# A change to a kernel

A Trainium2 kernel in Tile. Each change is traced through the code before it is run; then its result is given, and at the end why.

## The inputs

From the reference program:

~~~python
kernel_name = 'mk_seq_preln_d1_jaxref_r4_d8db09'
~~~

The reference program's inputs, by name, type and shape:

~~~text
L0_attn_x: float32 [8, 1024, 512]
L0_attn_W_to_kv: float32 [128, 512]
L0_attn_W_compress: float32 [64, 128]
L0_attn_ln_gamma: float32 [64]
L0_attn_ln_beta: float32 [64]
L0_attn_W_q_comp: float32 [64, 64]
L0_attn_W_kv_comp: float32 [128, 64]
L0_attn_W_comp2lat: float32 [128, 64]
L0_attn_W_out_res: float32 [512, 128]
L0_attn_b_out_res: float32 [512]
L0_ffn_W1: float32 [2048, 512]
L0_ffn_W2: float32 [512, 2048]
L0_ffn_W3: float32 [2048, 512]
~~~

## The kernel

This version passes the check below. Lines that stand in the diff are not repeated here, as marked.

~~~python
from contextlib import ExitStack
import numpy as np
import concourse.bass as bass
# ... lines 4 to 10 stand in the diff
AF = mybir.ActivationFunctionType
ALU = mybir.AluOpType
# ... lines 13 to 23 stand in the diff
    tc: tile.TileContext,
    x: bass.AP,
    wkv: bass.AP,
    wcT: bass.AP,
    wqkT: bass.AP,
    wv2: bass.AP,
    gam2: bass.AP,
    bet: bass.AP,
    wc2l: bass.AP,
    woutT: bass.AP,
    bout: bass.AP,
    w1t: bass.AP,
    w3t: bass.AP,
    w2t: bass.AP,
    cosd: bass.AP,
    sind: bass.AP,
    maskd: bass.AP,
    hadd: bass.AP,
    out: bass.AP,
):
# ... lines 44 to 310 stand in the diff
        OS = sp.tile([128, 512], F16, tag="QS", name=f"OS{g}", bufs=2)
# ... lines 312 to 427 stand in the diff
        0.133352146, 0.100000001, 0.0749894157, 0.0562341288, 0.0421696492, 0.0316227786,
        0.0237137359, 0.0177827943, 0.0133352149, 0.00999999978, 0.00749894232, 0.00562341325,
        0.00421696482, 0.00316227786, 0.00237137382, 0.00177827943, 0.00133352145, 0.00100000005,
        0.000749894185, 0.000562341302, 0.000421696488, 0.000316227786, 0.000237137385,
        0.00017782794, 0.00013335215], dtype=np.float32)
    fr = (inv[:, None] * np.arange(T, dtype=np.float32)[None, :]).astype(np.float32)
    fr = np.tile(fr.astype(np.float64), (4, 1))
    cos, sin = np.cos(fr).astype(np.float32), np.sin(fr).astype(np.float32)
    mask = np.where(np.arange(128)[None, :] > np.arange(128)[:, None],
                    np.float32(-1e37), np.float32(0)).astype(np.float32)
    h = np.ones((1, 1), np.float32)
    while h.shape[0] < 128:
        h = np.block([[h, h], [h, -h]])
    return cos, sin, mask, h.astype(np.float32)
def kernel(**inputs):
    import concourse.bacc as bacc
    from concourse.bass_utils import run_bass_kernel_spmd
    i = {k.replace("L0_", ""): np.asarray(v) for k, v in inputs.items()}
    wq, wkvc = i["attn_W_q_comp"], i["attn_W_kv_comp"]
    wk, wv = wkvc[0:64], wkvc[64:128]
    perm = np.r_[32:64, 0:32]
    plain = np.concatenate([wq, wk], 0).T
    rot = np.concatenate([wq[perm], wk[perm]], 0).T
    wqkT = np.stack([plain, rot], 1)
    gam = i["attn_ln_gamma"].reshape(64, 1)
    def blocks(w):
        return w.reshape(16, 128, 4, 128).transpose(0, 3, 2, 1).reshape(2048, 512)
    cos, sin, mask, had = _consts()
    arrs = {
        "x": i["attn_x"].reshape(8192, 512),
        "wkv": i["attn_W_to_kv"],
        "wcT": i["attn_W_compress"].T,
        "wqkT": np.concatenate([wqkT, wqkT], 0),
        "wv2": np.concatenate([wv, wv], 1),
        "gam2": np.concatenate([gam, gam], 0),
        "bet": i["attn_ln_beta"].reshape(64, 1),
        "wc2l": i["attn_W_comp2lat"],
        "woutT": i["attn_W_out_res"].T,
        "bout": i["attn_b_out_res"],
        "w1t": blocks(i["ffn_W1"]),
        "w3t": blocks(i["ffn_W3"]),
        "w2t": i["ffn_W2"].T,
        "cosd": cos,
        "sind": sin,
        "maskd": mask,
        "hadd": had,
    }
    arrs = {k: np.ascontiguousarray(v) for k, v in arrs.items()}
    nc = bacc.Bacc("TRN2", target_bir_lowering=False, num_devices=1, dynamic_dma_scratch_size=256)
    args = [nc.dram_tensor(k, v.shape, F32, kind="ExternalInput").ap() for k, v in arrs.items()]
    args.append(nc.dram_tensor("out", (8192, 512), F32, kind="ExternalOutput").ap())
    with tile.TileContext(nc) as tc:
        tile_latent_attn__then__fwht_ffn(tc, *args)
    r = run_bass_kernel_spmd(nc, [arrs], core_ids=[0])
    return r.results[0]["out"].reshape(8, 1024, 512)
~~~

## The check

Each version is built for the chip and then run in the instruction-level simulator with its race detector on. The run must end, and the outputs must be finite and agree with the reference within bounds. A version can fail by a data race, a semaphore race, a deadlock, NaN or inf, wrong values, a read of memory that it has not written, or a refusal by the build. The simulator fills memory that was never written with NaN and refuses most reads of bytes that still belong to an earlier tile. Tile gives a tile its slot at its first write; tiles of one tag take their slots in the order in which the code first writes them, while other ready work may be reordered; a deadlock over slots is found when the kernel is built. The race detector takes semaphore waits and drains, with what follows from them, as order. Queue order serves between TensorE's matmuls and transposes, except in the row-tile case below; on another engine it does not order a compute instruction's write after an earlier compute instruction's read, whatever the distance. It also counts as data races, when nothing orders them, two engines on one PSUM bank and 32-partition quadrant, reads included; two matmuls from different row tiles of one tiling mode into one bank and quadrant; and two Pool instructions in which different Q7 cores both read or both write the same 16 partitions, the cores being counted from each operand's start partition. A wait on an engine's compute instruction covers its earlier compute instructions. Most reads of SBUF or PSUM bytes last written under another tensor's name are refused, padding included.

## Change 1, to the kernel above

~~~diff
--- before.py
+++ after.py
@@ -4,7 +4,6 @@
 import concourse.tile as tile
 from concourse import bass_isa, mybir
 from concourse._compat import with_exitstack
-from concourse.masks import make_identity
 F16 = mybir.dt.float16
 F32 = mybir.dt.float32
 I32 = mybir.dt.int32
@@ -13,11 +12,17 @@
 AX = mybir.AxisListType
 T = 1024
 D = 512
-NG = 16
+NB = 8
+NCH = 2
+NP = 8
 EPS = 1e-5
-CW = 16.0
+CW = 64.0
 HK = 2.0 ** -22 / (CW * CW)
 NSC = 16.0
+PRODS = {
+    "P1": (0, 0), "P2": (1, 2), "P3": (6, 12), "P4": (2, 10),
+    "P5": (3, 4), "P6": (4, 6), "P7": (5, 8),
+}
 @with_exitstack
 def tile_latent_attn__then__fwht_ffn(
     ctx: ExitStack,
@@ -44,267 +49,314 @@
     nc = tc.nc
     V, S, G, PE = nc.vector, nc.scalar, nc.gpsimd, nc.tensor
     const = ctx.enter_context(tc.tile_pool(name="const", bufs=1))
-    wp = ctx.enter_context(tc.tile_pool(name="wp", bufs=1))
     sp = ctx.enter_context(tc.tile_pool(name="sp", bufs=1))
-    mm = ctx.enter_context(tc.tile_pool(name="mm", bufs=4, space=bass.MemoryType.PSUM))
-    at = ctx.enter_context(tc.tile_pool(name="at", bufs=4, space=bass.MemoryType.PSUM))
+    ps = ctx.enter_context(tc.tile_pool(name="ps", bufs=1, space=bass.MemoryType.PSUM))
+    dr = ctx.enter_context(tc.tile_pool(name="dr", bufs=1, space=bass.MemoryType.DRAM))
+    def bank(name, which="at", shape=(128, 512), dt=F32):
+        return ps.tile(list(shape), dt, tag=which, name=name, bufs={"mm": 5, "at": 3}[which])
     def ftile(name):
-        return sp.tile([128, 512], F32, tag="f", name=name, bufs=7)
+        return sp.tile([128, 512], F32, tag="f", name=name, bufs=6)
+    def gtile(name):
+        return sp.tile([128, 512], F32, tag="ft", name=name, bufs=9)
+    def tmp(shape, name, dt=F32):
+        return sp.tile(shape, dt, tag="hid", name=name, bufs=16)
     def stile(shape, name, dt=F32):
         return sp.tile(shape, dt, tag="s", name=name, bufs=24)
-    def load(shape, src, name, dt=F32, tmp=False):
-        t = sp.tile(shape, dt, tag="f", name=name, bufs=7) if tmp else const.tile(shape, dt, name=name)
+    def hilo(name):
+        return sp.tile([128, 2, 512], F16, tag="sp", name=name, bufs=4)
+    def load(shape, src, name, keep=False):
+        t = const.tile(shape, F32, name=name) if keep else tmp(shape, name)
         nc.sync.dma_start(t, src)
         return t
     xt = {}
-    def load_x(g):
-        for i in range(4):
-            r = g * 512 + i * 128
-            xt[g, i] = sp.tile([128, D], F32, tag="xy", name=f"x{g}_{i}", bufs=9)
-            nc.sync.dma_start(xt[g, i], x[r : r + 128, :])
-    load_x(0)
-    ident = const.tile([128, 128], F16, name="ident")
-    make_identity(nc, ident)
-    wkv_sb = load([128, D], wkv, "wkv_sb", tmp=True)
-    wcT_sb = load([128, 64], wcT, "wcT_sb", tmp=True)
-    wqkT_sb = load([128, 2, 128], wqkT, "wqkT_sb", tmp=True)
-    wv2_sb = load([64, 128], wv2, "wv2_sb", tmp=True)
+    def load_x(b, half):
+        for i in range(4 * half, 4 * half + 4):
+            r = b * T + i * 128
+            xt[b, i] = sp.tile([128, D], F32, tag="xy", name=f"x{b}_{i}", bufs=16)
+            nc.sync.dma_start(xt[b, i], x[r : r + 128, :])
+    load_x(0, 0)
+    wkv_sb = load([128, D], wkv, "wkv_sb")
+    wcT_sb = load([128, 64], wcT, "wcT_sb")
+    wqkT_sb = load([128, 2, 128], wqkT, "wqkT_sb")
+    wv2_sb = load([64, 128], wv2, "wv2_sb")
     gam_sb = load([128, 1], gam2, "gam_sb")
     bet_sb = load([64, 1], bet, "bet_sb")
-    wc2l_sb = load([128, 64], wc2l, "wc2l_sb", tmp=True)
-    cos_sb = load([128, T], cosd, "cos_sb")
-    sin_sb = load([128, T], sind, "sin_sb")
-    mask_sb = load([128, 128], maskd, "mask_sb")
-    had_sb = load([128, 128], hadd, "had_sb")
+    wc2l_sb = load([128, 64], wc2l, "wc2l_sb")
+    load_x(0, 1)
+    wo = load([128, D], woutT, "wo")
+    bo = load([128, D], bout.partition_broadcast(128), "bo")
+    cos_sb = load([128, T], cosd, "cos_sb", True)
+    sin_sb = load([128, T], sind, "sin_sb", True)
+    mask_sb = load([128, 128], maskd, "mask_sb", True)
+    had_sb = load([128, 128], hadd, "had_sb", True)
     nhalf = const.tile([128, 4], F32, name="nhalf")
     V.memset(nhalf, -0.5)
+    phalf = const.tile([128, 2], F32, name="phalf")
+    V.memset(phalf, 0.5)
     ones = const.tile([128, 1], F32, name="ones")
     V.memset(ones, 1.0)
-    def pow2_scale(mx, c, name, n=1):
+    def pow2_scale(mx, c, name, n=1, root=False):
         red = stile([128, n], f"{name}_red")
         G.partition_all_reduce(red, mx, 128, bass_isa.ReduceOp.max)
-        V.tensor_scalar(red, red, 2.0 ** -30, None, ALU.max)
+        V.tensor_scalar(red, red, 2.0 ** -60 if root else 2.0 ** -30, None, ALU.max)
+        if root:
+            G.tensor_tensor(red, red, phalf[:, 0:n], ALU.pow)
         e = stile([128, n], f"{name}_e")
         V.tensor_scalar(e.bitcast(I32), red.bitcast(I32), 0x7F800000, None, ALU.bitwise_and)
         s = stile([128, n], f"{name}_s")
         V.reciprocal(s, e)
-        if c != 1.0:
-            V.tensor_scalar(s, s, c, None, ALU.mult)
+        V.tensor_scalar(s, s, c, None, ALU.mult)
         return e, s
     def absmax(dst, src):
         V.tensor_reduce(dst, src, AX.X, ALU.max, apply_absolute_value=True)
-    psA = at.tile([128, 256], F32, tag="at", name="psA")
-    for k in range(4):
-        PE.matmul(psA[:, k * 64 : k * 64 + 64], wkv_sb[:, k * 128 : k * 128 + 128], wcT_sb,
-                  start=True, stop=True)
-    mA = stile([128, 1], "mA")
-    absmax(mA, psA)
-    _, sA = pow2_scale(mA, 2.0 ** 13, "sA")
-    aH = const.tile([128, 256], F16, name="aH")
-    aL = const.tile([128, 256], F16, name="aL")
-    S.activation(aH, psA, AF.Copy, scale=sA)
-    V.scalar_tensor_tensor(aL, psA, sA, aH, ALU.mult, ALU.subtract)
-    epc = const.tile([128, 1], F32, name="epc")
-    V.tensor_tensor(epc, sA, sA, ALU.mult)
-    V.tensor_scalar(epc, epc, EPS * 65536.0, None, ALU.mult)
-    wg = ftile("wg")
-    wgv = wg[:, 0:256].rearrange("p (a b) -> p a b", a=2)
-    V.tensor_scalar(wg[:, 0:256], wqkT_sb.rearrange("p a b -> p (a b)"), gam_sb, None, ALU.mult)
-    V.tensor_scalar(wgv[:, 1, 0:32], wgv[:, 1, 0:32], -1.0, None, ALU.mult)
-    V.tensor_scalar(wgv[:, 1, 64:96], wgv[:, 1, 64:96], -1.0, None, ALU.mult)
-    wab = ftile("wab")
-    V.tensor_scalar(wab[:, 0:128], wgv[:, 0, :], 0.0, None, ALU.max)
-    V.tensor_scalar(wab[:, 128:256], wgv[:, 0, :], 0.0, None, ALU.min)
-    V.tensor_tensor(wab[:, 0:128], wab[:, 0:128], wab[:, 128:256], ALU.subtract)
-    wrn = ftile("wrn")
-    wrv = wrn[:, 0:128]
-    V.tensor_copy(wrv, wqkT_sb[:, 1, :])
-    V.tensor_scalar(wrv[:, 0:32], wrv[:, 0:32], -1.0, None, ALU.mult)
-    V.tensor_scalar(wrv[:, 64:96], wrv[:, 64:96], -1.0, None, ALU.mult)
-    psB = at.tile([128, 4], F32, tag="at", name="psB")
-    PE.matmul(psB[:, 0:1], wqkT_sb[0:64, 0, :], bet_sb, start=True, stop=True)
-    PE.matmul(psB[:, 1:2], wrv[0:64, :], bet_sb, start=True, stop=True)
-    PE.matmul(psB[:, 2:3], wab[0:64, 0:128], ones[0:64], start=True, stop=True)
-    rb = stile([128, 4], "rb")
-    V.tensor_copy(rb[:, 0:3], psB[:, 0:3])
-    rbd = stile([128, 1], "rbd")
-    absmax(rbd, rb[:, 0:1])
-    V.scalar_tensor_tensor(rbd, rb[:, 2:3], 8.0, rbd, ALU.mult, ALU.add)
-    _, sQ = pow2_scale(rbd, 2.0 ** 13, "sQ")
-    qbias = const.tile([128, 2], F32, name="qbias")
-    V.tensor_scalar(qbias, rb[:, 0:2], sQ, None, ALU.mult)
-    kap = const.tile([128, 1], F32, name="kap")
-    V.reciprocal(kap, sQ)
-    V.tensor_tensor(kap, kap, kap, ALU.mult)
-    V.tensor_scalar(kap, kap, 0.125, None, ALU.mult)
-    wqs = ftile("wqs")
-    V.tensor_scalar(wqs[:, 0:256], wg[:, 0:256], sQ, 1.0 / NSC, ALU.mult, ALU.mult)
-    qwH = const.tile([128, 2, 128], F16, name="qwH")
-    qwL = const.tile([128, 2, 128], F16, name="qwL")
-    V.tensor_copy(qwH.rearrange("p a b -> p (a b)"), wqs[:, 0:256])
-    V.tensor_tensor(qwL.rearrange("p a b -> p (a b)"), wqs[:, 0:256],
-                    qwH.rearrange("p a b -> p (a b)"), ALU.subtract)
-    wo = ftile("wo")
-    nc.sync.dma_start(wo, woutT)
-    V.tensor_tensor(wo, wo, wkv_sb, ALU.add)
-    psY = at.tile([64, 512], F32, tag="at", name="psY")
-    PE.matmul(psY, wc2l_sb, wo, start=True, stop=True)
-    ysb = ftile("ysb")
-    S.copy(ysb[0:64, :], psY)
-    psM = at.tile([128, 512], F32, tag="at", name="psM")
-    PE.matmul(psM, wv2_sb, ysb[0:64, :], start=True, stop=True)
-    m0 = ftile("m0")
-    S.copy(m0[0:64, :], psM[0:64, :])
-    mg = ftile("mg")
-    V.tensor_scalar(mg, psM, gam_sb, None, ALU.mult)
-    mM = stile([128, 1], "mM")
-    absmax(mM, mg)
-    eM, sM = pow2_scale(mM, 2.0 ** 13, "sM")
-    moH = const.tile([128, 512], F16, name="moH")
-    moL = const.tile([128, 512], F16, name="moL")
-    S.activation(moH, mg, AF.Copy, scale=sM)
-    V.scalar_tensor_tensor(moL, mg, sM, moH, ALU.mult, ALU.subtract)
-    im4 = const.tile([128, 1], F32, name="im4")
-    V.tensor_scalar(im4, eM, 2.0 ** -15, None, ALU.mult)
-    betb = ftile("betb")
-    V.tensor_copy(betb[0:64, 0:128], bet_sb.broadcast_to([64, 128]))
-    psb = at.tile([128, 512], F32, tag="at", name="psb")
-    PE.matmul(psb, betb[0:64, 0:128], m0[0:64, :], start=True, stop=True)
-    bo = ftile("bo")
-    nc.sync.dma_start(bo, bout.partition_broadcast(128))
-    brow = const.tile([128, 512], F32, name="brow")
-    V.tensor_tensor(brow, psb, bo, ALU.add)
-    def ln_split_T(src, rs, mu, dst, nm):
-        z = ftile(f"z{nm}")
-        V.tensor_scalar(z, src, mu, rs, ALU.subtract, ALU.mult)
-        zs = sp.tile([128, 2, 512], F16, tag="sp", name=f"zs{nm}", bufs=2)
-        S.copy(zs[:, 0, :], z)
-        G.tensor_tensor(zs[:, 1, :], z, zs[:, 0, :], ALU.subtract)
-        pt = at.tile([128, 2, 4, 128], F16, tag="at", name=f"pt{nm}")
-        for hl in range(2):
-            for k in range(4):
-                PE.transpose(pt[:, hl, k, :], zs[:, hl, k * 128 : k * 128 + 128], ident)
-        V.tensor_copy(dst, pt)
+    def setup():
+        o = {}
+        psA = bank("psA", shape=(128, 256))
+        for k in range(4):
+            PE.matmul(psA[:, k * 64 : k * 64 + 64], wkv_sb[:, k * 128 : k * 128 + 128], wcT_sb,
+                      start=True, stop=True)
+        mA = stile([128, 1], "mA")
+        absmax(mA, psA)
+        _, sA = pow2_scale(mA, 2.0 ** 13, "sA")
+        o["aH"] = const.tile([128, 256], F16, name="aH")
+        o["aL"] = const.tile([128, 256], F16, name="aL")
+        S.activation(o["aH"], psA, AF.Copy, scale=sA)
+        V.scalar_tensor_tensor(o["aL"], psA, sA, o["aH"], ALU.mult, ALU.subtract)
+        epc = const.tile([128, 1], F32, name="epc")
+        V.tensor_tensor(epc, sA, sA, ALU.mult)
+        V.tensor_scalar(epc, epc, EPS * 65536.0, None, ALU.mult)
+        o["epc"] = epc
+        wg = tmp([128, 256], "wg")
+        wgv = wg.rearrange("p (a b) -> p a b", a=2)
+        wrv = tmp([128, 128], "wrv")
+        V.tensor_copy(wrv, wqkT_sb[:, 1, :])
+        for c in (0, 64):
+            V.tensor_scalar(wrv[:, c : c + 32], wrv[:, c : c + 32], -1.0, None, ALU.mult)
+        V.tensor_scalar(wgv[:, 0, :], wqkT_sb[:, 0, :], gam_sb, None, ALU.mult)
+        V.tensor_scalar(wgv[:, 1, :], wrv, gam_sb, None, ALU.mult)
+        wab = tmp([128, 256], "wab")
+        V.tensor_scalar(wab[:, 0:128], wgv[:, 0, :], 0.0, None, ALU.max)
+        V.tensor_scalar(wab[:, 128:256], wgv[:, 0, :], 0.0, None, ALU.min)
+        V.tensor_tensor(wab[:, 0:128], wab[:, 0:128], wab[:, 128:256], ALU.subtract)
+        psB = bank("psB", shape=(128, 4))
+        PE.matmul(psB[:, 0:1], wqkT_sb[0:64, 0, :], bet_sb, start=True, stop=True)
+        PE.matmul(psB[:, 1:2], wrv[0:64, :], bet_sb, start=True, stop=True)
+        PE.matmul(psB[:, 2:3], wab[0:64, 0:128], ones[0:64], start=True, stop=True)
+        rb = stile([128, 4], "rb")
+        V.tensor_copy(rb[:, 0:3], psB[:, 0:3])
+        rbd = stile([128, 1], "rbd")
+        absmax(rbd, rb[:, 0:1])
+        V.scalar_tensor_tensor(rbd, rb[:, 2:3], 8.0, rbd, ALU.mult, ALU.add)
+        _, sQ = pow2_scale(rbd, 2.0 ** 13, "sQ")
+        o["qbias"] = const.tile([128, 2], F32, name="qbias")
+        V.tensor_scalar(o["qbias"], rb[:, 0:2], sQ, None, ALU.mult)
+        kap = const.tile([128, 1], F32, name="kap")
+        V.reciprocal(kap, sQ)
+        V.tensor_tensor(kap, kap, kap, ALU.mult)
+        V.tensor_scalar(kap, kap, 0.125, None, ALU.mult)
+        o["kap"] = kap
+        wqs = tmp([128, 256], "wqs")
+        V.tensor_scalar(wqs, wg, sQ, 1.0 / NSC, ALU.mult, ALU.mult)
+        o["qwH"] = const.tile([128, 2, 128], F16, name="qwH")
+        o["qwL"] = const.tile([128, 2, 128], F16, name="qwL")
+        V.tensor_copy(o["qwH"].rearrange("p a b -> p (a b)"), wqs)
+        V.tensor_tensor(o["qwL"].rearrange("p a b -> p (a b)"), wqs,
+                        o["qwH"].rearrange("p a b -> p (a b)"), ALU.subtract)
+        V.tensor_tensor(wo, wo, wkv_sb, ALU.add)
+        psY = bank("psY", shape=(64, 512))
+        PE.matmul(psY, wc2l_sb, wo, start=True, stop=True)
+        ysb = tmp([64, 512], "ysb")
+        S.copy(ysb, psY)
+        psM = bank("psM")
+        PE.matmul(psM, wv2_sb, ysb, start=True, stop=True)
+        m0 = tmp([64, 512], "m0")
+        S.copy(m0, psM[0:64, :])
+        mg = tmp([128, 512], "mg")
+        V.tensor_scalar(mg, psM, gam_sb, None, ALU.mult)
+        mM = stile([128, 1], "mM")
+        absmax(mM, mg)
+        eM, sM = pow2_scale(mM, 2.0 ** 13, "sM")
+        o["moH"] = const.tile([128, 512], F16, name="moH")
+        o["moL"] = const.tile([128, 512], F16, name="moL")
+        S.activation(o["moH"], mg, AF.Copy, scale=sM)
+        V.scalar_tensor_tensor(o["moL"], mg, sM, o["moH"], ALU.mult, ALU.subtract)
+        o["im4"] = const.tile([128, 1], F32, name="im4")
+        V.tensor_scalar(o["im4"], eM, 2.0 ** -15, None, ALU.mult)
+        betb = tmp([64, 128], "betb")
+        V.tensor_copy(betb, bet_sb.broadcast_to([64, 128]))
+        psb = bank("psb")
+        PE.matmul(psb, betb, m0, start=True, stop=True)
+        o["brow"] = const.tile([128, 512], F32, name="brow")
+        V.tensor_tensor(o["brow"], psb, bo, ALU.add)
+        return o
     def ln_stats(tiles, nm):
         st = stile([128, 4, 6], f"st{nm}")
-        mv = stile([128, 4, 2], f"mv{nm}")
+        mv = const.tile([128, 4, 2], F32, tag=f"mv{nm[0]}", name=f"mv{nm}", bufs=3)
         for i, tl in enumerate(tiles):
             V.bn_stats(st[:, i, :], tl)
             V.bn_aggr(mv[:, i, :], st[:, i, :])
         v4 = stile([128, 4], f"v4{nm}")
         V.tensor_scalar(v4, mv[:, :, 1], EPS, 2.0 ** -16, ALU.add, ALU.mult)
-        rs = stile([128, 4], f"rs{nm}")
+        rs = const.tile([128, 4], F32, tag=f"rs{nm[0]}", name=f"rs{nm}", bufs=3)
         G.tensor_tensor(rs, v4, nhalf, ALU.pow)
         return mv, rs
-    KH, KL, N2, zT = {}, {}, {}, {}
-    def attention(g):
-        half = g % 2
-        if g + 1 < NG:
-            load_x(g + 1)
-        xs = [xt[g, i] for i in range(4)]
+    KH, KL, N2, LN2 = {}, {}, {}, {}
+    def attention(b, half, which="at"):
+        g = f"{b}_{half}"
+        xs = [xt[b, 4 * half + i] for i in range(4)]
         mv, rs = ln_stats(xs, f"a{g}")
-        pc = at.tile([128, 4, 64], F32, tag="at", name=f"pc{g}")
-        for i in range(4):
-            z1 = sp.tile([128, 2, 4, 128], F16, tag="tp", name=f"z1{g}_{i}", bufs=3)
-            ln_split_T(xs[i], rs[:, i : i + 1], mv[:, i, 0:1], z1, f"a{g}_{i}")
-            G.tensor_tensor(xs[i], xs[i], brow, ALU.add)
+        yield
+        pc = None
+        z1s = {}
+        def tpt(name):
+            if which == "mm":
+                return tmp([128, 2, 4, 128], name, F16)
+            return sp.tile([128, 2, 4, 128], F16, tag="tp", name=name, bufs=3)
+        def cproj(i):
             n = 0
             for k in range(4):
-                for zz, ww in ((0, aH), (1, aH), (0, aL)):
-                    PE.matmul(pc[:, i, :], z1[:, zz, k, :], ww[:, k * 64 : k * 64 + 64],
+                for zz, ww in ((0, c["aH"]), (1, c["aH"]), (0, c["aL"])):
+                    PE.matmul(pc[:, i, :], z1s[i][:, zz, k, :], ww[:, k * 64 : k * 64 + 64],
                               start=(n == 0), stop=(n == 11))
                     n += 1
+        for i in range(6):
+            if i == 2:
+                pc = bank(f"pc{g}", which, (128, 4, 64))
+            if i >= 2:
+                cproj(i - 2)
+            if i < 4:
+                z = ftile(f"z{g}_{i}")
+                V.tensor_scalar(z, xs[i], mv[:, i, 0:1], rs[:, i : i + 1], ALU.subtract, ALU.mult)
+                zs = hilo(f"zs{g}_{i}")
+                S.copy(zs[:, 0, :], z)
+                G.tensor_tensor(zs[:, 1, :], z, zs[:, 0, :], ALU.subtract)
+                G.tensor_tensor(xs[i], xs[i], c["brow"], ALU.add)
+                z1s[i] = tpt(f"z1{g}_{i}")
+                nc.sync.dma_start_transpose(z1s[i].rearrange("p a b c -> p (a b) c"),
+                                            zs.rearrange("p a b -> p (a b)"))
+            yield
         st = stile([128, 4, 6], f"stc{g}")
         mc = stile([128, 4, 2], f"mvc{g}")
         for i in range(4):
             V.bn_stats(st[:, i, :], pc[:, i, :])
             V.bn_aggr(mc[:, i, :], st[:, i, :])
         vc = stile([128, 4], f"vc{g}")
-        V.tensor_scalar(vc, mc[:, :, 1], epc, NSC ** -2, ALU.add, ALU.mult)
+        V.tensor_scalar(vc, mc[:, :, 1], c["epc"], NSC ** -2, ALU.add, ALU.mult)
         rc = stile([128, 4], f"rc{g}")
         G.tensor_tensor(rc, vc, nhalf, ALU.pow)
-        nT = sp.tile([128, 512], F16, tag="nT", name=f"nT{g}", bufs=1)
-        pn = at.tile([128, 512], F16, tag="at", name=f"pn{g}")
+        yield
+        nT = sp.tile([128, 4, 128], F16, tag="nT", name=f"nT{g}", bufs=1)
+        n2 = sp.tile([128, 4, 128], F16, tag="n2", name=f"n2{g}", bufs=3)
         for i in range(4):
             nf = sp.tile([128, 64], F32, tag="nf", name=f"nf{g}_{i}", bufs=3)
             V.tensor_scalar(nf, pc[:, i, :], mc[:, i, 0:1], rc[:, i : i + 1], ALU.subtract, ALU.mult)
-            n2 = sp.tile([128, 128], F16, tag="n2", name=f"n2{g}_{i}", bufs=12)
-            V.tensor_copy(n2[:, 0:64], nf)
-            V.tensor_tensor(n2[:, 64:128], nf, n2[:, 0:64], ALU.subtract)
-            N2[half * 4 + i] = n2
-            PE.transpose(pn[:, i * 128 : i * 128 + 128], n2, ident)
-        S.copy(nT, pn)
+            V.tensor_copy(n2[:, i, 0:64], nf)
+            V.tensor_tensor(n2[:, i, 64:128], nf, n2[:, i, 0:64], ALU.subtract)
+        N2[half] = n2
+        nc.sync.dma_start_transpose(nT, n2.rearrange("p a b -> p (a b)"))
+        yield
+        yield
+        pqs = []
+        for r in range(2):
+            pq = bank(f"pq{g}_{r}", which)
+            rhs = nT.rearrange("p a b -> p (a b)")
+            PE.matmul(pq, c["qwH"][:, r, :], rhs, start=True, stop=False)
+            PE.matmul(pq, c["qwL"][:, r, :], rhs, start=False, stop=True)
+            pqs.append(pq)
         qk = []
         for r, tab in ((0, cos_sb), (1, sin_sb)):
-            pq = at.tile([128, 512], F32, tag="at", name=f"pq{g}_{r}")
-            PE.matmul(pq, qwH[:, r, :], nT, start=True, stop=False)
-            PE.matmul(pq, qwL[:, r, :], nT, start=False, stop=True)
             q = ftile(f"q{g}_{r}")
-            V.scalar_tensor_tensor(q, pq, qbias[:, r : r + 1], tab[:, half * 512 : half * 512 + 512],
-                                   ALU.add, ALU.mult)
+            V.scalar_tensor_tensor(q, pqs[r], c["qbias"][:, r : r + 1],
+                                   tab[:, half * 512 : half * 512 + 512], ALU.add, ALU.mult)
             qk.append(q)
+        yield
         G.tensor_tensor(qk[0], qk[0], qk[1], ALU.add)
         q = qk[0]
         QS = sp.tile([128, 512], F16, tag="QS", name=f"QS{g}", bufs=2)
-        kh = sp.tile([128, 512], F16, tag="K", name=f"kh{g}", bufs=6)
-        kl = sp.tile([128, 512], F16, tag="K", name=f"kl{g}", bufs=6)
+        kh = sp.tile([128, 512], F16, tag="K", name=f"kh{g}", bufs=5)
+        kl = sp.tile([128, 512], F16, tag="K", name=f"kl{g}", bufs=5)
         KH[half], KL[half] = kh, kl
+        S.copy(kh[64:128, :], q[64:128, :])
         S.copy(QS[0:64, :], q[0:64, :])
-        S.copy(kh[64:128, :], q[64:128, :])
+        V.tensor_tensor(kl[64:128, :], q[64:128, :], kh[64:128, :], ALU.subtract)
         V.tensor_tensor(QS[64:128, :], q[0:64, :], QS[0:64, :], ALU.subtract)
-        V.tensor_tensor(kl[64:128, :], q[64:128, :], kh[64:128, :], ALU.subtract)
         V.tensor_copy(kh[0:64, :], kh[64:128, :])
         V.tensor_copy(kl[0:64, :], kl[64:128, :])
-        po = at.tile([128, 512], F32, tag="at", name=f"po{g}")
+        yield
         ssum = stile([128, 4, 2], f"ss{g}")
-        for i in range(4):
+        po = None
+        live = {}
+        def scores(i):
             qi = QS[:, i * 128 : i * 128 + 128]
             chunks = [(0, 4), (1, i + 1)] if half else [(0, i + 1)]
             nm = stile([128, 2], f"nm{g}_{i}")
             pss = []
             for ci, (kk, nb) in enumerate(chunks):
                 w = nb * 128
-                ps = at.tile([128, 512], F32, tag="at", name=f"ps{g}_{i}_{ci}")
-                PE.matmul(ps[:, 0:w], qi, KH[kk][:, 0:w], start=True, stop=False)
-                PE.matmul(ps[:, 0:w], qi, KL[kk][:, 0:w], start=False, stop=True)
+                p = bank(f"ps{g}_{i}_{ci}", which)
+                PE.matmul(p[:, 0:w], qi, KH[kk][:, 0:w], start=True, stop=False)
+                PE.matmul(p[:, 0:w], qi, KL[kk][:, 0:w], start=False, stop=True)
                 if ci == len(chunks) - 1:
-                    V.tensor_tensor(ps[:, w - 128 : w], ps[:, w - 128 : w], mask_sb, ALU.add)
-                V.tensor_reduce(nm[:, ci : ci + 1], ps[:, 0:w], AX.X, ALU.max, negate=True)
-                pss.append(ps)
+                    V.tensor_tensor(p[:, w - 128 : w], p[:, w - 128 : w], mask_sb, ALU.add)
+                V.tensor_reduce(nm[:, ci : ci + 1], p[:, 0:w], AX.X, ALU.max, negate=True)
+                pss.append(p)
             bm = stile([128, 1], f"bm{g}_{i}")
             if len(chunks) == 2:
-                V.scalar_tensor_tensor(bm, nm[:, 0:1], nm[:, 1:2], kap, ALU.min, ALU.mult)
+                V.scalar_tensor_tensor(bm, nm[:, 0:1], nm[:, 1:2], c["kap"], ALU.min, ALU.mult)
             else:
-                V.tensor_tensor(bm, nm[:, 0:1], kap, ALU.mult)
-            nblk = sum(c[1] for c in chunks)
-            j = 0
+                V.tensor_tensor(bm, nm[:, 0:1], c["kap"], ALU.mult)
+            pf = []
             for ci, (kk, nb) in enumerate(chunks):
                 w = nb * 128
                 p = ftile(f"p{g}_{i}_{ci}")
-                S.activation(p[:, 0:w], pss[ci][:, 0:w], AF.Exp, bias=bm, scale=kap,
+                S.activation(p[:, 0:w], pss[ci][:, 0:w], AF.Exp, bias=bm, scale=c["kap"],
                              accum_out=ssum[:, i, ci : ci + 1])
-                ph = sp.tile([128, 2, 512], F16, tag="sp", name=f"ph{g}_{i}_{ci}", bufs=2)
+                pf.append((kk, nb, p))
+            live[i] = pf
+        def probs(i):
+            res = []
+            for ci, (kk, nb, p) in enumerate(live[i]):
+                w = nb * 128
+                ph = hilo(f"ph{g}_{i}_{ci}")
                 V.tensor_scalar(ph[:, 0, 0:w], p[:, 0:w], 4096.0, None, ALU.mult)
                 V.scalar_tensor_tensor(ph[:, 1, 0:w], p[:, 0:w], 4096.0, ph[:, 0, 0:w],
                                        ALU.mult, ALU.subtract)
-                pp = at.tile([128, 4, 2, 128], F16, tag="at", name=f"pp{g}_{i}_{ci}")
-                for b in range(nb):
+                pT = tpt(f"pT{g}_{i}_{ci}")
+                if nb == 4:
+                    nc.sync.dma_start_transpose(pT.rearrange("p a b c -> p (a b) c"),
+                                                ph.rearrange("p a b -> p (a b)"))
+                else:
                     for hl in range(2):
-                        PE.transpose(pp[:, b, hl, :], ph[:, hl, b * 128 : b * 128 + 128], ident)
-                pT = sp.tile([128, 4, 2, 128], F16, tag="tp", name=f"pT{g}_{i}_{ci}", bufs=3)
-                S.copy(pT[:, 0:nb], pp[:, 0:nb])
-                for b in range(nb):
+                        nc.sync.dma_start_transpose(pT[:, hl, 0:nb], ph[:, hl, 0:w])
+                res.append((kk, nb, pT))
+            live[i] = res
+        def av(i):
+            nblk = sum(e[1] for e in live[i])
+            j = 0
+            for kk, nb, pT in live[i]:
+                for bk in range(nb):
                     for hl in range(2):
-                        PE.matmul(po[:, i * 128 : i * 128 + 128], N2[kk * 4 + b], pT[:, b, hl, :],
+                        PE.matmul(po[:, i * 128 : i * 128 + 128], N2[kk][:, bk, :], pT[:, hl, bk, :],
                                   start=(j == 0), stop=(j == 2 * nblk - 1))
                         j += 1
+        for i in range(4):
+            scores(i)
+            yield
+            if i >= 1:
+                if i == 1:
+                    po = bank(f"po{g}", which)
+                av(i - 1)
+            probs(i)
+            yield
+        yield
+        av(3)
         rsc = stile([128, 4], f"rsc{g}")
         if half:
             V.tensor_tensor(rsc, ssum[:, :, 0], ssum[:, :, 1], ALU.add)
             V.reciprocal(rsc, rsc)
         else:
             V.reciprocal(rsc, ssum[:, :, 0])
-        V.tensor_scalar(rsc, rsc, im4, None, ALU.mult)
+        V.tensor_scalar(rsc, rsc, c["im4"], None, ALU.mult)
         ot = ftile(f"ot{g}")
         S.copy(ot[0:64, :], po[64:128, :])
         V.tensor_tensor(ot[0:64, :], ot[0:64, :], po[0:64, :], ALU.add)
@@ -312,116 +364,355 @@
         S.activation(OS[0:64, :], ot[0:64, :], AF.Copy, scale=2.0 ** -14)
         V.scalar_tensor_tensor(OS[64:128, :], ot[0:64, :], 2.0 ** -14, OS[0:64, :],
                                ALU.mult, ALU.subtract)
+        yield
         for i in range(4):
-            pf = at.tile([128, 512], F32, tag="at", name=f"pf{g}_{i}")
-            PE.matmul(pf, OS[:, i * 128 : i * 128 + 128], moH, start=True, stop=False)
-            PE.matmul(pf, OS[:, i * 128 : i * 128 + 128], moL, start=False, stop=True)
+            pf = bank(f"pf{g}_{i}", which)
+            PE.matmul(pf, OS[:, i * 128 : i * 128 + 128], c["moH"], start=True, stop=False)
+            PE.matmul(pf, OS[:, i * 128 : i * 128 + 128], c["moL"], start=False, stop=True)
             V.scalar_tensor_tensor(xs[i], pf, rsc[:, i : i + 1], xs[i], ALU.mult, ALU.add)
-        mv, rs = ln_stats(xs, f"f{g}")
-        zt = sp.tile([128, 2, 4, 512], F16, tag="zT", name=f"zT{g}", bufs=2)
+            if i % 2:
+                yield
+        LN2[b, half] = ln_stats(xs, f"f{g}")
+        yield
+    zc = {}
+    def zcgen(b):
+        zc[b] = sp.tile([128, 2, 14, 512], F16, tag="zc", name=f"zc{b}", bufs=1)
         for i in range(4):
-            ln_split_T(xs[i], rs[:, i : i + 1], mv[:, i, 0:1],
-                       zt[:, :, :, i * 128 : i * 128 + 128], f"f{g}_{i}")
-        zT[g] = zt
-    w13, a1, iv, w2, hid = {}, {}, {}, {}, {}
-    def prep13(h):
-        ms = stile([128, 2], f"ms{h}")
+            za, zb = ftile(f"za{b}_{i}"), ftile(f"zb{b}_{i}")
+            for half, z in ((0, za), (1, zb)):
+                mv, rs = LN2[b, half]
+                V.tensor_scalar(z, xt[b, 4 * half + i], mv[:, i, 0:1], rs[:, i : i + 1],
+                                ALU.subtract, ALU.mult)
+            ta, tb = ftile(f"ta{b}_{i}"), ftile(f"tb{b}_{i}")
+            lo_, hi_ = slice(0, 256), slice(256, 512)
+            V.tensor_tensor(ta[:, lo_], zb[:, lo_], za[:, lo_], ALU.subtract)
+            G.tensor_tensor(tb[:, lo_], zb[:, hi_], zb[:, lo_], ALU.subtract)
+            V.tensor_tensor(ta[:, hi_], zb[:, hi_], ta[:, lo_], ALU.subtract)
+            V.tensor_tensor(tb[:, hi_], za[:, hi_], ta[:, hi_], ALU.subtract)
+            yield
+            for n, (src, kb, nk) in enumerate(((za, 0, 4), (ta, 4, 4), (tb, 8, 4), (zb, 12, 2))):
+                h = hilo(f"zs{b}_{i}_{n}")
+                w = nk * 128
+                sv = src[:, 512 - w : 512]
+                S.copy(h[:, 0, 0:w], sv)
+                (G if n % 2 else V).tensor_tensor(h[:, 1, 0:w], sv, h[:, 0, 0:w], ALU.subtract)
+                for hl in range(2):
+                    nc.sync.dma_start_transpose(
+                        zc[b][:, hl, kb : kb + nk, i * 128 : i * 128 + 128], h[:, hl, 0:w])
+                if n == 1:
+                    yield
+            yield
+    wd = {(p, m): dr.tile([128, 3584], F16, name=f"wd{p}_{m}") for p in range(NP) for m in range(2)}
+    wsb = {}
+    gs = {}
+    def wtile(b, p, m):
+        wsb[b, p, m] = sp.tile([128, 2, 7, 2, 128], F16, tag="w13", name=f"w{b}_{p}_{m}", bufs=3)
+        return wsb[b, p, m]
+    def load_w(b, p, m):
+        w = wtile(b, p, m)
+        nc.sync.dma_start(w.rearrange("p a b c d -> p (a b c d)"), wd[p, m])
+    def wscale():
+        ss = const.tile([128, 2, 16], F32, name="wss")
+        for h in range(16):
+            for m, wt in enumerate((w1t, w3t)):
+                r = gtile(f"wn{h}_{m}")
+                nc.sync.dma_start(r, wt[h * 128 : h * 128 + 128, :])
+                S.activation(r, r, AF.Square, accum_out=ss[:, m, h : h + 1])
+                if m:
+                    yield
+        mx = stile([128, 2], "wmx")
+        for m in range(2):
+            V.tensor_reduce(mx[:, m : m + 1], ss[:, m, :], AX.X, ALU.max)
+        e, s = pow2_scale(mx, CW, "ws", 2, root=True)
+        gs["s"] = const.tile([128, 2], F32, name="gs_s")
+        V.tensor_copy(gs["s"], s)
+        gs["a1"] = const.tile([128, 1], F32, name="gs_a1")
+        V.tensor_scalar(gs["a1"], e[:, 0:1], 1.0 / (512.0 * CW), None, ALU.mult)
+        gs["iv"] = const.tile([128, 1], F32, name="gs_iv")
+        V.tensor_scalar(gs["iv"], e[:, 0:1], e[:, 1:2], 32.0, ALU.mult, ALU.mult)
+        yield
+    def prep13(p, m):
+        wt = (w1t, w3t)[m]
         raw = []
-        for m, wt in enumerate((w1t, w3t)):
-            r = ftile(f"wr{h}_{m}")
+        for j in range(2):
+            r = gtile(f"wr{p}_{m}_{j}")
+            h = 2 * p + j
             nc.sync.dma_start(r, wt[h * 128 : h * 128 + 128, :])
-            absmax(ms[:, m : m + 1], r)
             raw.append(r)
-        e, s = pow2_scale(ms, CW, f"w{h}", 2)
-        for m in range(2):
-            wt = wp.tile([128, 2, 4, 128], F16, name=f"w{h}_{m}")
-            hi, lo = (wt[:, j].rearrange("p a b -> p (a b)") for j in range(2))
-            S.activation(hi, raw[m], AF.Copy, scale=s[:, m : m + 1])
-            V.scalar_tensor_tensor(lo, raw[m], s[:, m : m + 1], hi, ALU.mult, ALU.subtract)
-            w13[h, m] = wt
-        a1[h] = const.tile([128, 1], F32, name=f"a1_{h}")
-        V.tensor_scalar(a1[h], e[:, 0:1], 1.0 / (512.0 * CW), None, ALU.mult)
-        iv[h] = const.tile([128, 1], F32, name=f"iv_{h}")
-        V.tensor_scalar(iv[h], e[:, 0:1], e[:, 1:2], 32.0, ALU.mult, ALU.mult)
-    def ffn1(g, h):
-        ps = []
-        for m in range(2):
-            p = mm.tile([128, 512], F32, tag="mm", name=f"gu{g}_{h}_{m}", bufs=4)
-            n = 0
-            for k in range(4):
-                for a, b in ((0, 0), (0, 1), (1, 0)):
-                    PE.matmul(p, w13[h, m][:, a, k, :], zT[g][:, b, k, :],
-                              start=(n == 0), stop=(n == 11))
-                    n += 1
-            ps.append(p)
-        t = ftile(f"t{g}_{h}")
-        S.activation(t, ps[0], AF.Tanh, scale=a1[h])
-        V.scalar_tensor_tensor(t, t, 1.0, ps[0], ALU.add, ALU.mult)
-        V.scalar_tensor_tensor(t, ps[1], HK, t, ALU.mult, ALU.mult)
-        hd = sp.tile([128, 2, 512], F16, tag="hid", name=f"hid{g}_{h}", bufs=17)
-        S.copy(hd[:, 0, :], t)
-        G.tensor_tensor(hd[:, 1, :], t, hd[:, 0, :], ALU.subtract)
-        hid[g, h] = hd
+        yield
+        a11, a12 = raw[0][:, 0:256], raw[0][:, 256:512]
+        a21, a22 = raw[1][:, 0:256], raw[1][:, 256:512]
+        sa, sb = gtile(f"wsa{p}_{m}"), gtile(f"wsb{p}_{m}")
+        w = wtile(0, p, m)
+        hi, lo = (w[:, j].rearrange("p a b c -> p (a b c)") for j in range(2))
+        s = gs["s"][:, m : m + 1]
+        def split(src, o, n):
+            S.activation(hi[:, o : o + n], src, AF.Copy, scale=s)
+            V.scalar_tensor_tensor(lo[:, o : o + n], src, s, hi[:, o : o + n], ALU.mult, ALU.subtract)
+        G.tensor_tensor(sa[:, 0:256], a21, a22, ALU.add)
+        split(raw[0], 0, 512)
+        yield
+        G.tensor_tensor(sa[:, 256:512], sa[:, 0:256], a11, ALU.subtract)
+        split(a22, 512, 256)
+        yield
+        G.tensor_tensor(sb[:, 0:256], a11, a21, ALU.subtract)
+        split(sa, 768, 512)
+        yield
+        V.tensor_tensor(sb[:, 256:512], a12, sa[:, 256:512], ALU.subtract)
+        split(sb, 1280, 512)
+        nc.sync.dma_start(wd[p, m], w.rearrange("p a b c d -> p (a b c d)"))
+        yield
+    w2 = {}
     iw2 = const.tile([128, 1], F32, name="iw2")
     def prep2():
         cur = {}
         for h in range(16):
-            r = ftile(f"w2r{h}")
+            r = gtile(f"w2r{h}")
             nc.sync.dma_start(r, w2t[h * 128 : h * 128 + 128, :])
-            p = mm.tile([128, 512], F32, tag="mm", name=f"hd{h}", bufs=4)
+            p = bank(f"hd{h}", "mm")
             PE.matmul(p, had_sb, r, start=True, stop=True)
-            cur[h] = wp.tile([128, 512], F32, tag="w2", name=f"w2a{h}", bufs=18)
+            cur[h] = sp.tile([128, 512], F32, tag="w2", name=f"w2a{h}", bufs=17)
             S.copy(cur[h], p)
+            yield
         for lv in range(4):
             d = 1 << lv
-            nxt = {}
+            n = 0
             for h in range(16):
                 if h & d:
                     continue
-                for o, op in ((h, ALU.add), (h + d, ALU.subtract)):
-                    nxt[o] = wp.tile([128, 512], F32, tag="w2", name=f"w2b{lv}_{o}", bufs=18)
-                    e = V if (h ^ (h >> 1) ^ (o >> lv)) & 1 else G
-                    e.tensor_tensor(nxt[o], cur[h], cur[h + d], op)
-            cur = nxt
-        mw = stile([128, 16], "mw")
+                t = gtile(f"w2b{lv}_{h}")
+                e = V if n % 3 == 2 else G
+                n += 1
+                e.tensor_tensor(t, cur[h], cur[h + d], ALU.add)
+                e.tensor_tensor(cur[h + d], cur[h], cur[h + d], ALU.subtract)
+                S.copy(cur[h], t)
+                yield
+        mw = const.tile([128, 16], F32, name="mw")
         for h in range(16):
-            V.tensor_scalar(cur[h], cur[h], iv[h], None, ALU.mult)
             absmax(mw[:, h : h + 1], cur[h])
+            if h % 4 == 3:
+                yield
         m1 = stile([128, 1], "m1")
         V.tensor_reduce(m1, mw, AX.X, ALU.max)
-        e, s = pow2_scale(m1, 2.0 ** 13, "sw2")
-        V.tensor_scalar(iw2, e, 2.0 ** -13 / float(np.sqrt(2048.0)), None, ALU.mult)
+        e, s0 = pow2_scale(m1, 2.0 ** 13, "sw2")
+        V.tensor_scalar(iw2, e, gs["iv"], 2.0 ** -13 / float(np.sqrt(2048.0)), ALU.mult, ALU.mult)
+        s = const.tile([128, 1], F32, name="sw2k")
+        V.tensor_copy(s, s0)
+        yield
         for h in range(16):
-            w2[h] = wp.tile([128, 2, 512], F16, tag="w2", name=f"w2f{h}", bufs=18)
+            w2[h] = sp.tile([128, 2, 512], F16, tag="w2", name=f"w2f{h}", bufs=17)
             S.activation(w2[h][:, 0, :], cur[h], AF.Copy, scale=s)
             V.scalar_tensor_tensor(w2[h][:, 1, :], cur[h], s, w2[h][:, 0, :], ALU.mult, ALU.subtract)
-    def ffn2(g):
-        for i in range(4):
-            p = mm.tile([128, 512], F32, tag="mm", name=f"o{g}_{i}", bufs=4)
-            n = 0
-            for h in range(16):
-                for a, b in ((0, 0), (0, 1), (1, 0)):
-                    PE.matmul(p, hid[g, h][:, a, i * 128 : i * 128 + 128], w2[h][:, b, :],
-                              start=(n == 0), stop=(n == 47))
+            if h % 2:
+                yield
+    hid = {}
+    tg = {}
+    later = []
+    def tick():
+        for e in list(later):
+            e[0] -= 1
+        for e in list(later):
+            if e[0] <= 0:
+                later.remove(e)
+                e[1]()
+    def prod(u, nm, bk, start):
+        wi, kb = PRODS[nm]
+        w, z = wsb[u["b"], u["p"], u["m"]], zc[u["b"]]
+        n = 0
+        for k in range(2):
+            for a, q in ((0, 0), (0, 1), (1, 0)):
+                PE.matmul(bk, w[:, a, wi, k, :], z[:, q, kb + k, :],
+                          start=(start and n == 0), stop=(n == 5), skip_group_check=True)
+                n += 1
+    def consume(u, ab, src):
+        b, p = u["b"], u["p"]
+        nm = f"{b}_{p}_{ab}"
+        if u["m"] == 0:
+            t = gtile(f"t{nm}")
+            S.activation(t, src, AF.Tanh, scale=gs["a1"])
+            V.scalar_tensor_tensor(t, t, 1.0, src, ALU.add, ALU.mult)
+            tg[ab, p] = t
+        else:
+            t = tg.pop((ab, p))
+            V.scalar_tensor_tensor(t, src, HK, t, ALU.mult, ALU.mult)
+            hd = sp.tile([128, 2, 512], F16, tag="hid", name=f"hid{nm}", bufs=16)
+            S.copy(hd[:, 0, :], t)
+            G.tensor_tensor(hd[:, 1, :], t, hd[:, 0, :], ALU.subtract)
+            hid[b, p, ab] = hd
+    def p4(u):
+        prod(u, "P4", u["X"], False)
+        later.append([1, lambda: consume(u, "21", u["X"])])
+    def p3(u):
+        prod(u, "P3", u["Z"], False)
+        V.tensor_tensor(u["s2"], u["s2"], u["Z"], ALU.add)
+        later.append([1, lambda: consume(u, "12", u["s2"])])
+    def run_unit(u, prev):
+        nm = f"{u['b']}_{u['p']}_{u['m']}"
+        u["X"] = bank(f"X{nm}", "mm")
+        prod(u, "P1", u["X"], True)
+        s1 = gtile(f"s1{nm}")
+        S.copy(s1, u["X"])
+        yield
+        Y = bank(f"Y{nm}", "mm")
+        prod(u, "P2", Y, True)
+        V.tensor_tensor(s1, s1, Y, ALU.add)
+        later.append([2, lambda: consume(u, "11", s1)])
+        yield
+        if prev:
+            p4(prev)
+            yield
+        prod(u, "P6", u["X"], False)
+        u["s2"] = gtile(f"s2{nm}")
+        S.copy(u["s2"], u["X"])
+        yield
+        u["Z"] = bank(f"Z{nm}", "mm")
+        prod(u, "P5", u["Z"], True)
+        yield
+        if prev:
+            p3(prev)
+            yield
+        prod(u, "P7", u["X"], False)
+        s3 = gtile(f"s3{nm}")
+        S.copy(s3, u["X"])
+        V.tensor_tensor(s3, s3, u["Z"], ALU.add)
+        later.append([2, lambda: consume(u, "22", s3)])
+        yield
+    acc = {}
+    def f2_part(b, i, pairs, first, last):
+        if first:
+            acc[i] = bank(f"o{b}_{i}_{pairs[0]}", "mm")
+        hf = i // 4
+        c0 = (i % 4) * 128
+        n, tot = 0, 6 * len(pairs)
+        for p in pairs:
+            for hb in range(2):
+                h = hid[b, p, "%d%d" % (hb + 1, hf + 1)]
+                for a, q in ((0, 0), (0, 1), (1, 0)):
+                    PE.matmul(acc[i], h[:, a, c0 : c0 + 128], w2[2 * p + hb][:, q, :],
+                              start=(first and n == 0), stop=(last and n == tot - 1))
                     n += 1
-            y = xt[g, i]
-            V.scalar_tensor_tensor(y, p, iw2, y, ALU.mult, ALU.add)
-            r = g * 512 + i * 128
+    def f2_done(b, i, final):
+        y = xt[b, i]
+        V.scalar_tensor_tensor(y, acc[i], iw2, y, ALU.mult, ALU.add)
+        if final:
+            r = b * T + i * 128
             nc.sync.dma_start(out[r : r + 128, :], y)
-    attention(0)
-    for g in range(NG):
-        if g == 0:
-            for h in range(16):
-                prep13(h)
-                ffn1(0, h)
-            prep2()
-            attention(1)
-        else:
-            if g + 1 < NG:
-                attention(g + 1)
-            for h in range(16):
-                ffn1(g, h)
-        ffn2(g)
+    def f2(b, ch, u):
+        pr = list(range(ch * NP // NCH, (ch + 1) * NP // NCH))
+        final = ch == NCH - 1
+        f2_part(b, 0, pr[:2], True, False)
+        yield
+        p4(u)
+        yield
+        f2_part(b, 0, pr[2:-1], False, False)
+        yield
+        p3(u)
+        yield
+        for i in (1, 2):
+            f2_part(b, i, pr[:2], True, False)
+            yield
+            f2_part(b, i, pr[2:-1], False, False)
+            yield
+        for i in range(3):
+            f2_part(b, i, pr[-1:], False, True)
+            f2_done(b, i, final)
+            yield
+        for i in range(3, 8):
+            f2_part(b, i, pr[:2], True, False)
+            yield
+            f2_part(b, i, pr[2:], False, True)
+            f2_done(b, i, final)
+            yield
+    def drain(it):
+        if it is not None:
+            for _ in it:
+                pass
+    def chain(*its):
+        for it in its:
+            yield from it
+    def att_next(b):
+        load_x(b, 0)
+        yield
+        yield
+        yield from attention(b, 0)
+        load_x(b, 1)
+        yield
+        yield
+        yield from attention(b, 1)
+    with tc.manual_schedule():
+        c = setup()
+        a0, a1 = attention(0, 0, "mm"), attention(0, 1, "at")
+        wsc = wscale()
+        w2p = prep2()
+        next(a0)
+        next(a0)
+        more = True
+        while more:
+            more = False
+            for it in (a0, a1, wsc, w2p, w2p):
+                if next(it, 0) is None:
+                    more = more or it in (a0, a1, wsc)
+        drain(wsc)
+        units = [(b, ch, p, m) for b in range(NB) for ch in range(NCH)
+                 for p in range(ch * NP // NCH, (ch + 1) * NP // NCH) for m in range(2)]
+        preps = {0: prep13(0, 0), 1: prep13(0, 1)}
+        z = zcgen(0)
+        more = True
+        while more:
+            more = False
+            for it in (z, preps[0], w2p):
+                if next(it, 0) is None:
+                    more = more or it is not w2p
+        drain(preps[0])
+        prev = None
+        side = None
+        n = 0
+        for q, (b, ch, p, m) in enumerate(units):
+            first = p % (NP // NCH) == 0 and m == 0
+            lastu = (p + 1) % (NP // NCH) == 0 and m == 1
+            if first and ch == 0:
+                drain(side)
+                side = att_next(b + 1) if b + 1 < NB else None
+            if b == 0:
+                pre = preps.get(q + 1)
+                if q + 2 < len(units):
+                    nb, _, np_, nm_ = units[q + 2]
+                    if nb == 0:
+                        preps[q + 2] = prep13(np_, nm_)
+                        next(preps[q + 2])
+                    else:
+                        load_w(nb, np_, nm_)
+            else:
+                pre = None
+                if q + 2 < len(units):
+                    nb, _, np_, nm_ = units[q + 2]
+                    load_w(nb, np_, nm_)
+            u = {"b": b, "p": p, "m": m}
+            for _ in run_unit(u, prev):
+                tick()
+                n += 1
+                if pre is not None:
+                    next(pre, None)
+                if b == 0 and ch == 0:
+                    next(w2p, None)
+                    next(w2p, None)
+                if side is not None and n % 2:
+                    next(side, None)
+            drain(pre)
+            prev = u
+            if lastu:
+                if b == 0 and ch == 0:
+                    drain(w2p)
+                if ch == NCH - 1:
+                    drain(side)
+                    side = zcgen(b + 1) if b + 1 < NB else None
+                for _ in f2(b, ch, u):
+                    tick()
+                    if side is not None:
+                        next(side, None)
+                while later:
+                    tick()
+                prev = None
 def _consts():
     inv = np.array([
         1.0, 0.749894202, 0.562341332, 0.421696514, 0.316227764, 0.237137362, 0.177827939,
~~~

### Trace

1. Hunks in order.
   - Imports: `make_identity` goes, and with it `ident` and all PE transposes.
   - Constants: `NB`, `NCH`, `NP`, `CW = 64.0`, and the product table `PRODS`.
   - Pools: PSUM tags become `mm` (5) and `at` (3). New SBUF tags or depths: `f` 6, `ft` 9, `hid` 16 (shared with `tmp`), `sp` 4, `xy` 16. A DRAM pool is added.
   - Setup moves into `setup()`, with `tmp` tiles.
   - `attention` becomes a generator using `dma_start_transpose`; tags `tp` 3, `n2` 3, `K` 5.
   - New: `zcgen` (`zc`, 1 slot), `wscale`, `prep13`, `load_w` (`w13`, 3 slots, spilled to `wd`), in-place `prep2` (`w2`, 17).
   - FFN1 is a seven-product scheme (`run_unit`, `p3`, `p4`, `consume`). FFN2 runs in two chunks. All is driven under `tc.manual_schedule()`.

2. SBUF space, bytes per partition.
   - sp: f 12288, ft 18432, hid 32768, s 2304, sp 8192, xy 32768, tp 6144, nT 1024, n2 3072, nf 768, QS 2048, K 5120, zc 28672, w13 21504, w2 34816. Sum 209920.
   - const: cos and sin 8192, mask and had 1024, aH/aL 1024, qwH/qwL 1024, moH/moL 2048, brow 2048, twelve small 32-byte tiles 384, mv/rs 384, wss 128, mw 64. Sum 16320.
   - Total 226240 against 224 KiB = 229376, with the scratch set to 256. The old version adds up to about 228896 and builds, so the limit is not the 208 KiB figure. It fits. PSUM is 5 + 3 = 8 banks, exactly full.

3. Is the seven-product algebra right?
   - `prep13` gives w indices 0 a11, 1 a12, 2 a22, 3 a21+a22, 4 that minus a11, 5 a11−a21, 6 a12 minus index 4.
   - `zcgen` gives kb 0 B11, 2 B21, 4 B12−B11, 6 B22−(B12−B11), 8 B22−B12, 10 B21 minus kb 6, 12 B22.
   - P1+P2 = C11 (`s1`). X after P6 plus Z (P5, then P3) = C12. X after P7 plus Z with only P5 = C22 (`s3`). X after P4, whose operand is already sign-flipped, = C21.
   - `s3` reads Z in its own unit, before `p3(u)`, so Z holds P5 only. The names "21" and "12" match `"%d%d" % (hb + 1, hf + 1)` and `w2[2 * p + hb]`. Closed.

4. Does accumulation into X and Z survive the reads between products? `prod(..., start and n == 0)` starts once per bank; later products use start False. The Trainium skill's PSUM page says VectorE and ScalarE leave the written bits alone, so P6 adds to P1. Each of X, Y, Z owns a bank. In `po` and `pc`, column group i ends before group i+1 starts, so a clear of the bank's bits loses nothing. Closed.

5. Ranges. Row-norm scaling bounds weight combinations by a few times 64. z is about 256 times a normalised value, and differences reach about four times that, inside fp16. A pessimistic hidden value is (128·22.6·256)²·2·2⁻²²/4096, about 64. `iw2` takes `gs["iv"]` with the same 32·e·e form, so the scales cancel. Closed.

6. Python order: does `prep2` read `gs["iv"]` before `wscale` sets it? `prep2` yields 16+32+4 = 52 times first, at two per round; `wscale` finishes by about round 18, with `prep2` near 36. `KH[0]` exists for `a1` because `a0` is two steps ahead. Closed.

7. PSUM slots. Units: X, Z of the previous unit and X, Y of the current make four; `p4` plus its one-tick consumer frees the old X before the new Z. In `f2`, acc 0, 1, 2 coexist with X and Z of the last unit, but those end with `p4` and `p3` before acc 1. In `at`, half 1 holds `po` and two score banks: three. Closed.

8. `zc` has one slot. `zcgen(b+1)` writes its first transpose at the second yield of `f2`, and `p3(u)`, which reads `zc[b]`, comes after the third. Does this close a cycle? The transposes wait for the P3 matmuls. Those need `w`, `zc[b]` and Z, all present. The `sp` tag holds the four `h` tiles produced meanwhile. No instruction ahead of `p3` needs the blocked transposes. Closed.

9. `w13` has three slots. For b ≥ 1, `load_w` for q+2 comes at the start of unit q while q−1, q and q+1 are live; it waits for `p3(prev)`. Batch 1, unit 2 (n starts at 120): side steps fall at yields 1, 3, 5 and 7. Yield 1 emits the transpose of `z1s[3]`, yield 5 emits `cproj(3)`, and `p3(prev)` follows. If the sync queue kept code order strictly, `cproj(3)` would wait for a transpose behind `load_w`, which waits for `p3` behind `cproj(3)`: a cycle. But `load_w` needs a slot at its first write, and the transpose belongs to another tag. By the stated Tile rule, other ready work may be reordered, so the transpose can go first. The definition of `manual_schedule` is not printed, so this remains a risk rather than a finding.

10. `ft` has nine slots. In unit 2, at the third tick, live tiles are raw of prep 3 (two), raw of prep 4 (two), t21, t12, old s2, s1 and sa: nine. `consume(u, "11", s1)` asks for a tenth before the consume of "21" frees t21. The consume of "21" needs only t21 and X, both ready, and its `hid` slot. The tag's first-write order is not broken by running it early, since it writes no new `ft` tile. With ready work moved ahead it closes; with strict order per engine it would not. This is the same dependence as step 9.

11. Other tags. `hid`: nine loads plus eight setup temporaries is 17, but `wcT_sb` dies after psA, before `betb`. Each chunk makes 16 hidden tiles and `f2` reads all before the next chunk. `w2`: `w2f0` takes slot 17, then each `cur[h]` frees one. `xy`: batch b+1 reuses b−1's slots, stored by then. `tp`: at most two or three. `K`: kl of the next half waits for a tile already finished. Closed.

12. Operand legality. Transposes are fp16, 128 partitions, multiples of 128 columns, into SBUF from sync, meeting the Trainium skill's DMA page; all issue from one engine, so there is no second transposing stream. `wd` is written before `load_w` reads it, as a tracked DRAM dependency. GpSimd operands are all SBUF. Each VectorE op has at most one PSUM input, and its two-SBUF-input pairs start in one quadrant. `ssum` column 1 is read only when `half` wrote it; `betb` and `m0` are fully written before use. Closed.

13. Weighing. The riskiest new accesses are the tenth `ft` tile and the fourth `w13` tile; they end in a build deadlock only if engine order is frozen. The stated rule that ready work may be reordered, with the consume of "21" and the `z1s[3]` transpose ready, closes both. No race, stale read, range fault or illegal operand was found. The forecast is a pass, with deadlock the chief alternative.

Verdict before the run: it passes the check (chance of passing: 62 in 100).

### Result

The version deadlocked.

~~~text
DeadlockException: Deadlock detected!
Tile t0_1_11_1681 (needed by I-1682, InstActivation from kernel.py::532) is waiting for a slot of tag 'ft' of pool 'sp' (bufs=9); all of that tag's slots are held by s10_1_0_1632, s20_0_1_1560, t0_0_12_1588, t0_0_21_1548, wr1_1_0_1497, wr1_1_1_1499, wr2_0_0_1621, wr2_0_1_1623, wsa1_1_1638.
If the tiles on a line above must be live at the same time, raise bufs= for their tag or give some of them another tag.
  line 770, in kernel: with tile.TileContext(nc) as tc:
~~~

## Trying a fix

Step 10 counted this: `t0_1_11` is the tenth tile of `ft` (`bufs=9`), blocked behind `t0_0_21`, whose freeing work follows it on the same engines. Order stays fixed, so `ft` needs ten, and step 9's `load_w` must follow `p3(prev)`; unit 14 claims its slot early too.

~~~diff
--- before.py
+++ after.py
@@ -58,5 +58,5 @@
         return sp.tile([128, 512], F32, tag="f", name=name, bufs=6)
     def gtile(name):
-        return sp.tile([128, 512], F32, tag="ft", name=name, bufs=9)
+        return sp.tile([128, 512], F32, tag="ft", name=name, bufs=10)
     def tmp(shape, name, dt=F32):
         return sp.tile(shape, dt, tag="hid", name=name, bufs=16)
@@ -681,11 +681,6 @@
                         preps[q + 2] = prep13(np_, nm_)
                         next(preps[q + 2])
-                    else:
-                        load_w(nb, np_, nm_)
             else:
                 pre = None
-                if q + 2 < len(units):
-                    nb, _, np_, nm_ = units[q + 2]
-                    load_w(nb, np_, nm_)
             u = {"b": b, "p": p, "m": m}
             for _ in run_unit(u, prev):
@@ -700,4 +695,6 @@
                     next(side, None)
             drain(pre)
+            if q + 2 < len(units) and units[q + 2][0] > 0:
+                load_w(units[q + 2][0], *units[q + 2][2:])
             prev = u
             if lastu:
~~~

In code order the `ft` peak is ten: four raw tiles, `t21`, `t12`, old `s2`, `s1`, `sa` and `t11`. The tenth adds 2048 bytes, about 228350 in all, below 229376. `load_w` after the unit's loop waits only for matmuls already written, so no transpose that those matmuls need stands behind it, and prep 15 gets its slot first. Values or races that the deadlock hid, such as in the transposes, remain the main risk. Chance of passing: 69 in 100.

The patched version passed the check.

The run confirms that the patch cures the deadlock with the seven-product scheme intact; it was not run on a chip. Ten is the code-order peak, so `bufs=10` covers it, for 2048 more bytes per partition. The `load_w` hunk was not tested alone. It places each load after its unit's code instead of before it. By step 2's sums the new total is 226240 + 2048 = 228288 bytes, not the 228350 given before the run; it fits either way. In `f2`, side transposes into one-slot `zc` still stand before `p3(u)`, a place to watch.

## Why change 1 failed

The message does not state the deciding rule, but it fits only this reading: under `tc.manual_schedule()` a first write that finds no slot holds back what stands later on its engine, so a release must not depend on that later work. The consume of "21" needs ScalarE's `S.copy` behind the blocked Tanh. Before the change no such block was printed, and `ffn1` used up its `t` in the call that made it.

On a chip. The build stops while the instructions are being ordered, so no program exists and nothing reaches a chip.

The trace in hindsight. Step 10 had the fault in hand, then closed with "With ready work moved ahead it closes". That assumed Tile would run the consume of "21" before the blocked Tanh inside `with tc.manual_schedule():`, a block whose name points the other way and whose rule is not printed. The lenient reading should have been the doubtful one. Step 13 repeated the error.

Step 9 leaned on the same assumption. The start-of-unit `load_w(nb, np_, nm_)` asks for a fourth `w13` tile before `p3(prev)` releases one, which in code order is a likely second deadlock, though no run showed it. The patched version issues that load after the unit's loop.

To carry over. When a kernel under `manual_schedule` delays work through a list such as `later`, count each tag's live tiles at every first write in code order. Where the count exceeds the slots, a release that stands later in the code serves only if neither it nor anything it waits for is queued behind the blocked write. In unit 2 the first write of `s1` is already a tenth `ft` tile in code order, yet it got its slot: VectorE, which that write does not block, reads the previous unit's `s3` for the last time. The Tanh's tenth tile had no such release.
